# A change to a kernel

A Trainium2 kernel in raw Bass. Each change is traced through the code before it is run; then its result is given, and at the end why.

## The inputs

The reference program's inputs, by name, type and shape:

~~~text
x: float32 [4, 256, 256]
fside_BxSxS_0: float32 [4, 256, 256]
cond_512: float32 [4, 64]
L0_cond_w: float32 [256]
L0_cond_u: float32 [256]
L0_attn_Wq: float32 [2048, 256]
L0_attn_bq: float32 [2048]
L0_attn_Wk: float32 [512, 256]
L0_attn_bk: float32 [512]
L0_attn_Wv: float32 [512, 256]
L0_attn_bv: float32 [512]
L0_attn_Wo: float32 [256, 2048]
L0_attn_bo: float32 [256]
L0_attn_key_weights: float32 [32]
L0_cond2_w: float32 [256]
L0_cond2_u: float32 [256]
L0_ffn_gate_w: float32 [8, 256]
L0_ffn_w_gate: float32 [8, 256, 176]
L0_ffn_w_up: float32 [8, 256, 176]
L0_ffn_w_down: float32 [8, 176, 256]
L0_ffn_shgate_w: float32 [256]
L0_ffn_shw_gate: float32 [256, 352]
L0_ffn_shw_up: float32 [256, 352]
L0_ffn_shw_down: float32 [352, 256]
L1_cond_w: float32 [256]
L1_cond_u: float32 [256]
L1_attn_w1: float32 [320, 256]
L1_attn_b1: float32 [320]
L1_attn_conv_w: float32 [320, 320, 4]
L1_attn_conv_b: float32 [320]
L1_attn_wa: float32 [320, 320]
L1_attn_ba: float32 [320]
L1_attn_wx: float32 [320, 320]
L1_attn_bx: float32 [320]
L1_attn_lam: float32 [320]
L1_attn_w2: float32 [256, 320]
L1_attn_b2: float32 [256]
L1_cond2_w: float32 [256]
L1_cond2_u: float32 [256]
L1_ffn_wg: float32 [256, 8]
L1_ffn_fc1_w: float32 [8, 256, 1024]
L1_ffn_fc1_b: float32 [8, 1024]
L1_ffn_fc2_w: float32 [8, 1024, 256]
L1_ffn_fc2_b: float32 [8, 256]
L2_cond_w: float32 [256]
L2_cond_u: float32 [256]
L2_attn_Wq: float32 [256, 2048]
L2_attn_Wk: float32 [256, 2048]
L2_attn_Wv: float32 [256, 2048]
L2_attn_Wo: float32 [2048, 256]
L2_attn_bo: float32 [256]
L2_cond2_w: float32 [256]
L2_cond2_u: float32 [256]
L2_ffn_weight: float32 [256, 256]
L2_ffn_scale_weight: float32 [256]
L2_ffn_bias: float32 [256]
L3_cond_w: float32 [256]
L3_cond_u: float32 [256]
L3_attn_time_decay: float32 [256]
L3_attn_time_first: float32 [256]
L3_attn_time_mix_k: float32 [1, 1, 256]
L3_attn_time_mix_v: float32 [1, 1, 256]
L3_attn_time_mix_r: float32 [1, 1, 256]
L3_attn_Wk: float32 [256, 256]
L3_attn_Wv: float32 [256, 256]
L3_attn_Wr: float32 [256, 256]
L3_attn_Wo: float32 [256, 256]
L3_cond2_w: float32 [256]
L3_cond2_u: float32 [256]
L3_ffn_gate_w: float32 [8, 256]
L3_ffn_w_gate: float32 [8, 256, 176]
L3_ffn_w_up: float32 [8, 256, 176]
L3_ffn_w_down: float32 [8, 176, 256]
L3_ffn_sw_gate: float32 [256, 704]
L3_ffn_sw_up: float32 [256, 704]
L3_ffn_sw_down: float32 [704, 256]
L3_ffn_shared_gate_w: float32 [256, 1]
~~~

## The kernel

This version passes the check below. Parts that the changes do not touch are left out, as marked.

~~~python
from contextlib import ExitStack
import numpy as np
import concourse.bass as bass
from concourse import mybir
P = 128
NB, T, C = 4, 256, 256
NT = NB * T
CH = C // P
HALF = NT // 2
NL = 8
NP = CH * NB
TOGETHER = ((0,), (1,), (2,), (3,), (4,), (5, 6, 7))
HD = 64
L0_PAIRS, L0_GROUP = 4, 4
NE, EH = 8, 176
# ... lines 16 to 39 left out
class Steps:
    def __init__(self, eng, sem):
        self.eng, self.sem, self.base, self.n = eng, sem, 0, 0
    def mark(self, ins):
        self.n += 1
        return ins.then_inc(self.sem, 1)
    def wait(self):
        self.eng.wait_ge(self.sem, self.base + self.n)
# ... lines 48 to 56 left out
def build_program(nc, io):
    outer = ExitStack()
    def sem(name):
        return outer.enter_context(nc.semaphore(name))
    def keep(name, shape, dt=F32):
        return outer.enter_context(nc.sbuf_tensor(name, shape, dt))
# ... lines 63 to 76 left out
    ek, ekv = (scan_inputs.enter_context(nc.sbuf_tensor(n, [P, CH, NT], F32)) for n in ("ek", "ekv"))
# ... lines 78 to 83 left out
    xin_ready = sem("xin_ready")
# ... lines 85 to 88 left out
    dstep, astep, pstep = steps["dve"], steps["act"], steps["pool"]
    def need(eng, semaphore, count):
        if not isinstance(count, int) or count > 0:
            eng.wait_ge(semaphore, count)
# ... lines 93 to 96 left out
    def turn_of(l, i):
        group = next(g for g in TOGETHER if l in g)
        return NP * group[0] + len(group) * i + l - group[0]
    def piece_scan(dve, l, i, k, step):
# ... lines 101 to 104 left out
        kind, src = ((0, ekv), (1, ek))[(step - 1) // 2]
# ... lines 106 to 108 left out
        ins = dve.tensor_tensor_scan(scans[:, k, kind, 1, 0:T - 1][:, ::-1], part(src, i)[:, 1:T][:, ::-1],
                                     dec.to_broadcast([P, T - 1]), 0.0, ALU.add, ALU.mult)
# ... lines 111 to 113 left out
        for step in range(5):
            piece_scan(dve, l, i, k, step)
    def piece_act(act, l, i, k):
        act.wait_ge(uk_ready, turn_of(l, i) + 1)
        act.activation(terms[:, k, 1, :], uk[:, k, :], ACT.Exp).then_inc(euk_ready, 1)
    def piece_sum(pool, l, i, k, step):
        if step == 0:
            pool.wait_ge(euk_ready, turn_of(l, i) + 1)
            pool.wait_ge(scans_ready, turn_of(l, i) + 1)
            pstep.mark(pool.tensor_tensor(sums[:, k, :, :], scans[:, k, :, 0, :], scans[:, k, :, 1, :], ALU.add))
        elif step == 1:
            pstep.mark(pool.tensor_tensor(terms[:, k, 0, :], terms[:, k, 1, :], part(fside, i), ALU.mult))
        else:
            pstep.wait()
            pool.tensor_tensor(sums[:, k, :, :], sums[:, k, :, :], terms[:, k, :, :], ALU.add).then_inc(sums_ready, 1)
    def piece_pool(pool, l, i, k):
        for step in range(3):
            piece_sum(pool, l, i, k, step)
    PIECE_POOL_STEPS = 2
    def piece_quotient(dve, l, i, k, step):
        den = sums[:, k, 1, :]
        if step == 0:
            dve.wait_ge(sums_ready, turn_of(l, i) + 1)
            dstep.mark(dve.tensor_scalar(den, den, 1e-8, None, ALU.max))
        elif step == 1:
            dstep.wait()
            dstep.mark(dve.reciprocal(den, den))
        else:
            dstep.wait()
            dstep.mark(dve.tensor_tensor(part(mod[:, l % 3], i), sums[:, k, 0, :], den, ALU.mult))
    def piece_finish(dve, l, i, k):
        for step in range(3):
            piece_quotient(dve, l, i, k, step)
# ... lines 147 to 161 left out
    def condition_act(act, sig):
        for h in range(2):
            half = slice(h * HALF, (h + 1) * HALF)
            act.activation(sig[:, :, half], xT[:, :, half], ACT.Sigmoid).then_inc(sig_ready, 1)
    def condition_dve(dve, l, sig):
        dstep.wait()
        for b in range(NB):
            if b % 2 == 0:
                dve.wait_ge(sig_ready, 2 * l + b // 2 + 1)
            c = slice(b * T, (b + 1) * T)
            ins = dve.scalar_tensor_tensor(out=xin[:, :, c], in0=sig[:, :, c], scalar=gain[:, b:b + 1],
                                           in1=mod[:, l % 3, :, c], op0=ALU.mult, op1=ALU.mult)
            if b % 2:
# ... lines 175 to 180 stand in the diff
            small = st.enter_context(nc.sbuf_tensor("small", [P, 8 * NB], F32))
            wexp = st.enter_context(nc.sbuf_tensor("wexp", [P, 2, 2 * NL], F32))
            fmin = st.enter_context(nc.sbuf_tensor("fmin", [P, CH, NT], F32))
            s_vec, s_x, s_f, s_c, s_id = sem("ld_vecs"), sem("ld_x"), sem("ld_f"), sem("ld_cond"), sem("ld_ident")
            s_tfsum, s_tf, s_fmin, s_ek, s_wexp = (sem(n) for n in ("tf_sum", "tf", "f_min", "ek_rdy", "w_exp"))
            s_zero, s_ekv = sem("zeroed"), sem("ekv_rdy")
            block = st.enter_context(nc.Block())
            @block.sync
            def _(sp):
                sp.dma_start(fside[:, :, :], io["fT"]).then_inc(s_f, 16)
                sp.dma_start(vecs[:, :], io["vecs"]).then_inc(s_vec, 16)
# ... lines 192 to 197 stand in the diff
            def _(pool):
                pool.memset(scans[:, :, :, :, :], 0.0).then_inc(s_zero, 1)
                block_pool(pool, 0)
            @block.scalar
            def _(act):
                act.wait_ge(s_vec, 16)
                astep.link(act.activation(wexp[:, 0, :], vecs[:, 0:2 * NL], ACT.Exp))
                act.activation(wexp[:, 1, :], wexp[:, 0, :], ACT.Exp, scale=-1.0).then_inc(s_wexp, 1)
# ... lines 206 to 229 left out
                dve.wait_ge(s_zero, 1)
                block_dve(dve, 0)
    stage_first()
    def stage_l0_attn(l):
# ... lines 234 to 245 stand in the diff
            wo = sb("wo", [P, L0_GROUP, C])
# ... lines 247 to 253 stand in the diff
            qr = sb("qr", [P, 2, NT])
            probs = sb("probs", [P, 4, 768])
            stats = sb("stats", [P, 4, 16])
            probT = sb("probT", [P, 2, 2, 384])
            oT = sb("oT", [P, OT, NT])
            cols = sb("cols", [P, 32])
            ps_s = st.enter_context(nc.psum_tensor("ps_s", [P, 2, 1024], F32))
# ... lines 261 to 276 stand in the diff
            for c in range(L0_PAIRS):
                for u, what in SLOT.items():
                    n = c + 1 if u in NEXT else c
                    if n < L0_PAIRS and (n, what) not in order:
                        order[n, what] = len(order)
            def bank(n, what):
                return ps_o if n == 0 and order[n, what] in (1, 3, 5, 7) else ps_p
            def slot_item(c, u):
# ... lines 285 to 287 left out
                if n == L0_PAIRS or order[n, SLOT[u]] < len(START):
                    return None
                return n, SLOT[u]
            emptied, last = {}, (s["proj_evac"], len(START))
            for c in range(L0_PAIRS):
                for u in range(NU):
# ... lines 294 to 307 stand in the diff
            def prob(g):
                return (probs[:, g % 4, 0:512].rearrange("p (r t) -> p r t", r=2),
# ... lines 310 to 356 stand in the diff
                    rs = stats[:, g % 4, 12:16]
                    pool.tensor_tensor(p1, p1, rs[:, 0:2].unsqueeze(2).to_broadcast([P, 2, T]), ALU.mult)
# ... lines 359 to 382 stand in the diff
                    h = int(what[-1])
                    act.wait_ge(s["proj_done"], order[n, what] + 1)
                    ps = bank(n, what)[:, :]
# ... lines 386 to 402 stand in the diff
                        ins = act.activation(out, ps, ACT.Identity)
                    ins.then_inc(s["proj_evac"], 1)
                def exps(g):
                    act.wait_ge(s["max_ready"], g + 1)
                    for i in range(4):
                        src, dst = scores(g)[i // 2], prob(g)[i // 2]
                        ins = act.activation(dst[:, i % 2, :], src[:, i % 2, :], ACT.Exp,
                                             bias=stats[:, g % 4, 4 + i:5 + i], scale=-1.0,
                                             accum_out=stats[:, g % 4, 8 + i:9 + i])
                    ins.then_inc(s["exp_done"], 1)
                def pt_evac(g):
                    act.wait_ge(s["pt_ready"], g + 1)
                    act.activation(probT[:, g % 2, 1, :], ps_t[:, 1, 0:384], ACT.Identity).then_inc(s["pt_act"], 1)
# ... lines 416 to 422 stand in the diff
                                   bias=vec("bv", c)).then_inc(s["o_evac"], 1)
                condition_act(act, sig)
                for what in START:
                    evac(0, what)
# ... lines 427 to 458 stand in the diff
                        out = kr[:, n % 2, :, :].rearrange("p b t -> p (b t)")
                    else:
                        i = 4 * n + what
                        if i >= 2:
                            dve.wait_ge(s["s_ready"], NB * (i - 1))
                        out = qr[:, i % 2, :]
                    dve.tensor_tensor(out, t1[:, :], t2[:, :], ALU.add).then_inc(s["rope_done"], 1)
                def max_rows(g):
                    dve.wait_ge(s["s_ready"], g + 1)
# ... lines 468 to 471 left out
                    ins.then_inc(s["max_ready"], 1)
                def recip(g):
                    dve.wait_ge(s["exp_done"], g + 1)
                    dve.reciprocal(stats[:, g % 4, 12:16], stats[:, g % 4, 8:12]).then_inc(s["recip_ready"], 1)
# ... lines 476 to 483 stand in the diff
                four = VEC["kw"][0]
                dstep.link(dve.tensor_scalar(cols[:, 0:16], vecs[:, four:four + 16], HD ** -0.5, None, ALU.mult))
                four = VEC["bq"][0]
                dve.tensor_tensor(cols[:, 16:32], cols[:, 0:16], vecs[:, four:four + 16], ALU.mult).then_inc(s["cols_ready"], 1)
                condition_dve(dve, l, sig)
# ... lines 489 to 538 stand in the diff
                    h = int(what[-1])
                    i = order[n, what]
                    if i < len(START):
# ... lines 542 to 551 stand in the diff
                            for k in range(CH):
                                ins = pe.matmul(ps[:, t * P:(t + 1) * P],
                                                xin[:, k, h * HALF + t * P:h * HALF + t * P + P], wv[:, k, :],
                                                start=(k == 0), stop=(k == CH - 1))
                    else:
                        w = wk if what[0] == "k" else wq[:, int(what[1])]
                        for k in range(CH):
# ... lines 559 to 580 stand in the diff
                        for r in range(2):
                            h = slice(HD * r, HD * r + HD)
                            ins = pe.matmul(view[:, r, :], qr[h, (4 * c + m) % 2, b * T + tile * P:b * T + tile * P + P],
                                            kr[h, c % 2, b, 0:n], start=True, stop=True)
                    ins.then_inc(s["s_ready"], 1)
                def turn(g):
                    pe.wait_ge(s["norm_done"], g + 1)
                    need(pe, s["pt_dve"], g)
                    need(pe, s["pt_act"], g)
                    p1, p0 = prob(g)
                    for r in range(2):
                        pe.transpose(ps_t[:, r, 0:128], p0[:, r, :], ident[:, :])
                        pe.transpose(ps_t[:, r, 128:256], p1[:, r, 0:128], ident[:, :])
                        ins = pe.transpose(ps_t[:, r, 256:384], p1[:, r, 128:256], ident[:, :])
                    ins.then_inc(s["pt_ready"], 1)
                def weigh(g):
                    c, u = divmod(g, NU)
                    b = u % NB
                    if u == 0:
                        pe.wait_ge(s["proj_evac"], len(START) if c == 0 else order[c, "v1"] + 1)
                    pe.wait_ge(s["pt_dve"], g + 1)
                    pe.wait_ge(s["pt_act"], g + 1)
                    need(pe, s["o_evac"], g)
                    for key in range(2):
                        for r in range(2):
                            o = ps_o[64 * r:64 * r + 64, key * P:T]
                            ins = pe.matmul(o, vtok[:, c % 2, 2 * b + key, 64 * r:64 * r + 64],
# ... lines 608 to 637 stand in the diff
    def route_dve(dve, lt, one, rank, n):
        bc = lambda v: v.unsqueeze(2).to_broadcast([P, 8, NE])
        dstep.link(dve.tensor_reduce(one[:, 2, :], lt[:, 0, :, :], AX_X, ALU.max))
# ... lines 641 to 656 left out
    moe_sems = {n: sem("moe_" + n) for n in moe_names}
    moe_left = {n: 0 for n in moe_names}
    def stage_moe(l, name):
# ... lines 660 to 662 left out
        with ExitStack() as st:
            def sb(n, shape, dt=F32):
                return st.enter_context(nc.sbuf_tensor(name + n, shape, dt))
# ... lines 666 to 691 left out
            def _(sp):
                sp.dma_start(wgate[:, :, :], io[name + "_gate"]).then_inc(s["ld_gate"], 16)
                sp.dma_start(rank[:, :, :], io["rank"]).then_inc(s["ld_gate"], 16)
                for ch in range(NCH):
                    after(sp, "gu_lo", ch - 1)
                    sp.dma_start(wgu[:, ch % 2, :], io[name + "_w"][ch][:, 0:2 * C]).then_inc(s[f"gu{ch % 2}"], 16)
                    if ch < 2:
                        sp.dma_start(wdn[:, ch, :], io[name + "_w"][ch][:, 2 * C:3 * C]).then_inc(s[f"dn{ch}"], 16)
                for ch in range(2, NCH):
# ... lines 701 to 704 left out
                    sp.dma_start(wdn[:, ch % 2, :], io[name + "_w"][ch][:, 2 * C:3 * C]).then_inc(s[f"dn{ch % 2}"], 16)
            @block.gpsimd
            def _(pool):
                def weigh(ch, which):
                    after(pool, "prod_ready", 2 * ch + 2)
                    pool.tensor_tensor(hid[:, ch, :], hid[:, ch, :], rowsb[:, which, :], ALU.mult).then_inc(s["hid_ready"], 1)
# ... lines 711 to 719 left out
            def _(act):
# ... lines 721 to 724 left out
                def dn_split(ch):
# ... lines 726 to 732 left out
                    for h in range(2):
                        half = slice(h * HALF, (h + 1) * HALF)
# ... lines 735 to 767 left out
            def _(dve):
# ... lines 769 to 772 left out
                def dn_split(ch):
                    k = ch % 2
                    for h in range(2):
                        half = slice(h * HALF, (h + 1) * HALF)
# ... lines 777 to 906 left out
    def stage_l1_attn(l):
# ... lines 908 to 910 left out
        with ExitStack() as st:
            def sb(n, shape, dt=F32):
                return st.enter_context(nc.sbuf_tensor("R_" + n, shape, dt))
# ... lines 914 to 947 left out
            def _(act):
# ... lines 949 to 971 left out
                def gates(h, j):
                    dst, b = ((rec, "ba"), (inp, "bx"))[j]
# ... lines 974 to 1099 left out
    def stage_l1_ffn(l):
        HC = FF // P
        with ExitStack() as st:
            def sb(n, shape, dt=F32):
                return st.enter_context(nc.sbuf_tensor("E_" + n, shape, dt))
# ... lines 1105 to 1114 left out
            before = sb("before", [P, NE * 16])
# ... lines 1116 to 1193 left out
                def turned(g):
                    act.wait_ge(s["rows_turned"], g + 1)
                    act.activation(dT[:, 0, g * HALF:(g + 1) * HALF], ps[:, 6, :], ACT.Identity).then_inc(s["dT_act"], 1)
# ... lines 1197 to 1249 left out
                def turned(g):
                    dve.wait_ge(s["rows_turned"], g + 1)
                    dve.tensor_copy(dT[:, 1, g * HALF:(g + 1) * HALF], ps[:, 7, :]).then_inc(s["dT_dve"], 1)
# ... lines 1253 to 1310 left out
                def turn(g):
                    pe.wait_ge(s[f"rows{g}"], 64)
                    if g == 0:
                        pe.wait_ge(s["tok_ready"], 1)
                    else:
                        pe.wait_ge(s["dT_act"], g)
                        pe.wait_ge(s["dT_dve"], g)
                    for a in range(4):
                        for k in range(CH):
                            ins = pe.transpose(ps[:, 6 + k, a * P:(a + 1) * P], rows[:, 4 * g + a, k * P:(k + 1) * P], ident[:, :])
                    ins.then_inc(s["rows_turned"], 1)
# ... lines 1322 to 1358 left out
    def stage_l2_attn(l):
# ... lines 1360 to 1362 left out
        with ExitStack() as st:
            def sb(n, shape, dt=F32):
                return st.enter_context(nc.sbuf_tensor("K_" + n, shape, dt))
            sig = sb("sig", [P, CH, NT])
            wqkv = sb("wqkv", [P, 2, CH, 3 * P])
            wo = sb("wo", [P, 2, C])
# ... lines 1369 to 1381 left out
            ps_o = st.enter_context(nc.psum_tensor("K_ps_o", [P, 2, HALF], F32))
# ... lines 1383 to 1403 left out
            def _(pool):
                pstep.mark(pool.memset(kv[:, :, :, :], 0.0))
                pool.memset(vs[:, :, :, :, HD:HS], 1.0).then_inc(s["zeroed"], 1)
                def split(p, k, n):
                    pool.wait_ge(s["w_hi"], p + 1)
                    pool.tensor_tensor(wqkv_lo[:, k, :, :], wqkv[:, k, :, :], wqkv_hi[:, k, :, :],
                                       ALU.subtract).then_inc(s["w_lo"], 1)
# ... lines 1411 to 1423 left out
            def _(act):
                def split(p, k, n):
                    act.wait_ge(s[f"wqkv{k}"], 16 * n + 16)
                    need(act, s["kvp_done"], 4 * (p - 1))
                    act.activation(wqkv_hi[:, k, :, :], wqkv[:, k, :, :], ACT.Identity).then_inc(s["w_hi"], 1)
# ... lines 1429 to 1438 left out
                def step(n, j, i):
# ... lines 1440 to 1456 left out
                def turned(n, k):
                    act.wait_ge(s["t_done"], n + 1)
                    need(act, s["y_done"], 2 * (n - 1))
                    act.activation(oT_hi[:, k, :], ps_t[:, :], ACT.Identity).then_inc(s["t_evac"], 1)
# ... lines 1461 to 1465 left out
            def _(dve):
                def turned(n, k):
                    dve.wait_ge(s["t_evac"], n + 1)
                    dve.tensor_tensor(oT_lo[:, k, :], ps_t[:, :], oT_hi[:, k, :], ALU.subtract).then_inc(s["t_low"], 1)
# ... lines 1470 to 1481 left out
                def step(n, j, i):
# ... lines 1483 to 1514 left out
            def _(pe):
# ... lines 1516 to 1550 left out
                def turn(n):
                    pe.wait_ge(s["quot_ready"], n + 1)
                    need(pe, s["t_low"], n)
                    for t in range(4):
                        ins = pe.transpose(ps_t[:, t * P:(t + 1) * P], quot[:, t, :], ident[:, :])
                    ins.then_inc(s["t_done"], 1)
# ... lines 1557 to 1562 left out
                def step(n, j, i):
# ... lines 1564 to 1594 left out
    def stage_l2_ffn(l):
        with ExitStack() as st:
# ... lines 1597 to 1602 left out
            half = lambda h: slice(h * HALF, (h + 1) * HALF)
# ... lines 1604 to 1631 left out
    def stage_l3_attn(l):
        LOW = -1.0e38
        with ExitStack() as st:
            def sb(n, shape, dt=F32):
                return st.enter_context(nc.sbuf_tensor("V_" + n, shape, dt))
# ... lines 1637 to 1639 left out
            rest = sb("rest", [P, 8])
# ... lines 1641 to 1651 left out
            half = lambda h: slice(h * HALF, (h + 1) * HALF)
# ... lines 1653 to 1669 left out
            def _(act):
# ... lines 1671 to 1676 left out
                def evac(g):
                    dst, ch, h = (k, v, r)[g // 4], g // 2 % 2, g % 2
# ... lines 1679 to 1692 left out
            def _(dve):
# ... lines 1694 to 1707 left out
                for ch in range(CH):
# ... lines 1709 to 1714 left out
                    before, after = top[:, ch, :, 0:T], top[:, ch, :, 1:T + 1]
# ... lines 1716 to 1745 left out
                for g in range(4):
                    dve.wait_ge(s["done"], 12 + g + 1)
# ... lines 1748 to 1750 left out
            def _(pe):
                pe.wait_ge(s["ld_w"], 16)
                for g in range(16):
# ... lines 1754 to 1761 left out
                    for c in range(CH):
                        src = mixed[:, j, c, half(h)] if j < 3 else r[:, c, half(h)]
                        ins = pe.matmul(ps[:, g % 8, :], w[:, j, c, m * P:(m + 1) * P], src, start=(c == 0), stop=(c == CH - 1))
                    ins.then_inc(s["done"], 1)
    def stage_last():
        with ExitStack() as st:
            stored = sem("stored")
            block = st.enter_context(nc.Block())
            @block.sync
            def _(sp):
# ... lines 1772 to 1777 stand in the diff
    stage_l2_attn(4)
    scan_inputs.close()
    stage_l2_ffn(5)
# ... lines 1781 to 1792 left out
def columns(v, n):
    return chunks(v.reshape(-1), 0, n).T
def lay_out(i):
# ... lines 1796 to 1825 left out
    wo = i["L0_attn_Wo"].reshape(C, 4, 2, 4, HD).transpose(1, 2, 4, 3, 0).reshape(4, P, 1024)
# ... lines 1827 to 1845 left out
    half = cw[:, 2 * P:].reshape(2, P, R1)
# ... lines 1847 to 1866 left out
def kernel(**inputs):
# ... lines 1868 to 1871 left out
    io = {n: nc.dram_tensor(n + "_dram", a.shape, mybir.dt.from_np(a.dtype), kind="ExternalInput").ap()
          for n, a in arrays.items()}
    io["yT"] = nc.dram_tensor("yT_dram", (P, CH, NT), F32, kind="ExternalOutput").ap()
# ... lines 1875 to 1878 left out
~~~

## The check

Each version is built for the chip and then run in the instruction-level simulator with its race detector on. The run must end, and the outputs must be finite and agree with the reference within bounds. A version can fail by a data race, a semaphore race, a deadlock, NaN or inf, wrong values, a read of memory that it has not written, or a refusal by the build. The simulator fills memory that was never written with NaN and refuses most reads of bytes that still belong to an earlier tile. The race detector takes semaphore waits and drains, with what follows from them, as order. Queue order serves between TensorE's matmuls and transposes, except in the row-tile case below; on another engine it does not order a compute instruction's write after an earlier compute instruction's read, whatever the distance. It also counts as data races, when nothing orders them, two engines on one PSUM bank and 32-partition quadrant, reads included; two matmuls from different row tiles of one tiling mode into one bank and quadrant; and two Pool instructions in which different Q7 cores both read or both write the same 16 partitions, the cores being counted from each operand's start partition. A wait on an engine's compute instruction covers its earlier compute instructions. Most reads of SBUF or PSUM bytes last written under another tensor's name are refused, padding included.

## Change 1, to the kernel above

~~~diff
--- before.py
+++ after.py
@@ -175,6 +175,10 @@
                 ins.then_inc(xin_ready, 1)
     tok_dram = nc.dram_tensor("token_scratch", (NT, C), F32, kind="Internal").ap()
     eo_dram = nc.dram_tensor("expert_out_scratch", (SLOTS, C), F32, kind="Internal").ap()
+    l0_weights = ExitStack()
+    wkvq = l0_weights.enter_context(nc.sbuf_tensor("wkvq", [P, 512 + 1024], F32))
+    w_early, w_late = sem("w_kv_q0_q1"), sem("w_q2_q3")
+    EARLY = 1024
     def stage_first():
         with ExitStack() as st:
             crep = st.enter_context(nc.sbuf_tensor("crep", [P, NB, 64], F32))
@@ -192,6 +196,8 @@
                 sp.dma_start(crep[:, :, :], io["cond"]).then_inc(s_c, 16)
                 sp.dma_start(xT[:, :, :], io["xT"]).then_inc(s_x, 16)
                 sp.dma_start(ident[:, :], io["ident"]).then_inc(s_id, 16)
+                sp.dma_start(wkvq[:, 0:EARLY], io["w_l0a"][0][:, 0:EARLY]).then_inc(w_early, 16)
+                sp.dma_start(wkvq[:, EARLY:1536], io["w_l0a"][0][:, EARLY:1536]).then_inc(w_late, 16)
                 sp.wait_ge(s_x, 16)
                 sp.wait_ge(s_id, 16)
             @block.gpsimd
@@ -234,12 +240,11 @@
         NU = L0_GROUP * NB
         ALL = L0_PAIRS * NU
         LAST = L0_PAIRS - 1
-        OT = L0_GROUP + 1
+        OT = L0_GROUP + 2
         with ExitStack() as st:
             def sb(name, shape, dt=F32):
                 return st.enter_context(nc.sbuf_tensor(name, shape, dt))
             sig = sb("sigA", [P, CH, NT])
-            wkvq = sb("wkvq", [P, 512 + 1024])
             wk = wkvq[:, 0:256].rearrange("p (k f) -> p k f", k=CH)
             wv = wkvq[:, 256:512].rearrange("p (k f) -> p k f", k=CH)
             wq = wkvq[:, 512:1536].rearrange("p (m k f) -> p m k f", m=L0_GROUP, k=CH)
@@ -247,7 +252,7 @@
             rope = sb("rope", [P, 2, T])
             mask = sb("mask", [P, T])
             kraw, kswap = sb("kraw", [P, NT]), sb("kswap", [P, NT])
-            qraw, qswap = sb("qraw", [P, NT]), sb("qswap", [P, NT])
+            qraw, qswap = sb("qraw", [P, 2, NT]), sb("qswap", [P, 2, NT])
             t1, t2 = sb("t1", [P, NT]), sb("t2", [P, NT])
             kr = sb("kr", [P, 2, NB, T])
             vtok = sb("vtok", [P, 2, 2 * NB, P])
@@ -261,16 +266,18 @@
             ps_t = st.enter_context(nc.psum_tensor("ps_t", [P, 2, 512], F32))
             ps_p = st.enter_context(nc.psum_tensor("ps_p", [P, HALF], F32))
             ps_o = st.enter_context(nc.psum_tensor("ps_o", [P, HALF], F32))
-            names = ("w_kvq w_wo ld_rope proj_done proj_evac s_ready max_ready exp_done recip_ready norm_done "
-                     "pt_ready pt_dve pt_act o_ready o_evac wo_done wo_added rope_done t1_ready swap_k swap_q "
-                     "cols_ready").split()
+            names = ("w_wo ld_rope proj_done proj_evac s_ready max_ready exp_done recip_ready norm_done "
+                     "pt_ready pt_dve pt_act o_ready o_evac wo_done wo_added rope_done t1_ready swap_k swap_q_even "
+                     "swap_q_odd swap_k_first swap_q_first cols_ready").split()
             s = {n: sem("A_" + n) for n in names}
             block = st.enter_context(nc.Block())
-            START = ("k0", "k1", "q00", "q01", "v0", "v1", "q10", "q11")
-            SLOT = {0: "v1", 2: "q20", 3: "q21", 6: "q30", 7: "q31", 9: "k0", 10: "k1", 11: "q00", 12: "q01",
-                    13: "v0", 14: "q10", 15: "q11"}
-            WO_SLOT = {1: 0, 4: 1, 5: 2, 8: 3}
-            NEXT = (9, 10, 11, 12, 13, 14, 15)
+            START = ("k0", "q00", "k1", "q01", "v0", "v1", "q10", "q11")
+            SLOT = {0: "v0", 1: "v1", 2: "q20", 3: "q21", 6: "q30", 7: "q31", 8: "q00", 9: "q01", 10: "k0", 11: "k1",
+                    14: "q10", 15: "q11"}
+            NEXT = (8, 9, 10, 11, 14, 15)
+            LAST_PART = {12: 0, 13: 1, 14: 2, 15: 3}
+            def wo_slot(c, u):
+                return ({4: 0, 5: 1, 12: 2, 13: 3} if c < LAST else {4: 0, 5: 1, 8: 2, 9: 3}).get(u) if c else None
             order = {}
             for what in START:
                 order[0, what] = len(order)
@@ -294,14 +301,21 @@
                     if slot_item(c, u):
                         emptied[slot_item(c, u)] = last
                         last = (s["proj_evac"], order[slot_item(c, u)] + 1)
-                    elif c and u in WO_SLOT:
-                        emptied[c - 1, WO_SLOT[u]] = last
-                        last = (s["wo_added"], 4 * (c - 1) + WO_SLOT[u] + 1)
-            def rope_turn(n, what):
-                return 5 * n + (0 if what == "k" else 1 + what)
+                    elif wo_slot(c, u) is not None:
+                        emptied[c - 1, wo_slot(c, u)] = last
+                        last = (s["wo_added"], 4 * (c - 1) + wo_slot(c, u) + 1)
+                    elif c == LAST and u in LAST_PART:
+                        emptied[c, LAST_PART[u]] = last
+                        last = (s["wo_added"], 4 * c + LAST_PART[u] + 1)
+            def turned(n, what):
+                return 5 * n + {0: 3, "k": 4, 1: 5, 2: 6, 3: 7}[what]
+            def swap_q(i):
+                return s[("swap_q_even", "swap_q_odd")[i % 2]]
             heads = lambda x, n: x.rearrange("p (b t) -> p b t", b=n)
             cosb = rope[:, 0:1, :].to_broadcast([P, NB, T])
             sinb = rope[:, 1:2, :].to_broadcast([P, NB, T])
+            cos2 = rope[:, 0:1, :].to_broadcast([P, 2, T])
+            sin2 = rope[:, 1:2, :].to_broadcast([P, 2, T])
             def scores(g):
                 both = ps_s[:, g % 2, :].rearrange("p (r t) -> p r t", r=2)
                 return both[:, :, 0:T], both[:, :, T:T + P]
@@ -310,47 +324,56 @@
                         probs[:, g % 4, 512:768].rearrange("p (r t) -> p r t", r=2))
             @block.sync
             def _(sp):
-                def load_kvq(n):
-                    if n:
-                        sp.wait_ge(s["proj_done"], order[n - 1, "q31"] + 1)
-                    sp.dma_start(wkvq[:, :], io["w_l0a"][n][:, 0:1536]).then_inc(s["w_kvq"], 16)
+                def load_early(n):
+                    sp.wait_ge(s["proj_done"], order[n - 1, "v1"] + 1 if n > 1 else len(START))
+                    sp.dma_start(wkvq[:, 0:EARLY], io["w_l0a"][n][:, 0:EARLY]).then_inc(w_early, 16)
+                def load_late(n):
+                    sp.wait_ge(s["proj_done"], order[n - 1, "q31"] + 1)
+                    sp.dma_start(wkvq[:, EARLY:1536], io["w_l0a"][n][:, EARLY:1536]).then_inc(w_late, 16)
                 def load_wo(n):
                     need(sp, s["wo_done"], 4 * n)
                     sp.dma_start(wo[:, :, :].rearrange("p m n -> p (m n)"),
                                  io["w_l0a"][n][:, 1536:2560]).then_inc(s["w_wo"], 16)
-                def swap(n, what):
-                    last = "k1" if what == "k" else "q%d1" % what
-                    src, dst, done = (kraw, kswap, "swap_k") if what == "k" else (qraw, qswap, "swap_q")
-                    sp.wait_ge(s["proj_evac"], order[n, last] + 1)
+                def swap(n, what, columns=slice(0, NT), last=1, done=None):
+                    if what == "k":
+                        sp.wait_ge(s["proj_evac"], order[n, "k%d" % last] + 1)
+                        src, dst, done = kraw, kswap, done or s["swap_k"]
+                    else:
+                        i = 4 * n + what
+                        sp.wait_ge(s["proj_evac"], order[n, "q%d%d" % (what, last)] + 1)
+                        src, dst, done = qraw[:, i % 2, :], qswap[:, i % 2, :], done or swap_q(i)
                     for q in range(4):
-                        sp.dma_start(dst[32 * q:32 * q + 32, :], src[32 * (q ^ 1):32 * (q ^ 1) + 32, :]) \
-                            .then_inc(s[done], 16)
-                load_kvq(0)
+                        sp.dma_start(dst[32 * q:32 * q + 32, columns], src[32 * (q ^ 1):32 * (q ^ 1) + 32, columns]) \
+                            .then_inc(done, 16)
                 sp.dma_start(rope[:, :, :], io["rope"]).then_inc(s["ld_rope"], 16)
                 sp.dma_start(mask[:, :], io["mask"]).then_inc(s["ld_rope"], 16)
+                swap(0, "k", slice(0, HALF), 0, s["swap_k_first"])
+                swap(0, 0, slice(0, HALF), 0, s["swap_q_first"])
+                swap(0, "k", slice(HALF, NT), 1)
+                swap(0, 0, slice(HALF, NT), 1)
+                swap(0, 1)
                 load_wo(0)
-                swap(0, "k")
-                swap(0, 0)
-                swap(0, 1)
                 for c in range(L0_PAIRS):
+                    if c < LAST:
+                        load_early(c + 1)
                     swap(c, 2)
                     swap(c, 3)
                     if c < LAST:
-                        load_kvq(c + 1)
+                        load_late(c + 1)
+                        swap(c + 1, 0)
+                        swap(c + 1, "k")
                         if c:
                             load_wo(c)
-                        swap(c + 1, "k")
-                        swap(c + 1, 0)
                         swap(c + 1, 1)
                     else:
                         load_wo(c)
             @block.gpsimd
             def _(pool):
                 def rope_cos(n, what):
-                    src, last = (kraw, "k1") if what == "k" else (qraw, "q%d1" % what)
+                    src, last = (kraw[:, :], "k1") if what == "k" else (qraw[:, what % 2, :], "q%d1" % what)
                     pool.wait_ge(s["proj_evac"], order[n, last] + 1)
-                    need(pool, s["rope_done"], rope_turn(n, what))
-                    pool.tensor_tensor(heads(t1[:, :], NB), heads(src[:, :], NB), cosb, ALU.mult).then_inc(s["t1_ready"], 1)
+                    pool.wait_ge(s["rope_done"], turned(n, what) - 1)
+                    pool.tensor_tensor(heads(t1[:, :], NB), heads(src, NB), cosb, ALU.mult).then_inc(s["t1_ready"], 1)
                 def norm(g):
                     pool.wait_ge(s["recip_ready"], g + 1)
                     p1, p0 = prob(g)
@@ -359,24 +382,25 @@
                     pool.tensor_tensor(p0, p0, rs[:, 2:4].unsqueeze(2).to_broadcast([P, 2, P]),
                                        ALU.mult).then_inc(s["norm_done"], 1)
                 pool.wait_ge(s["ld_rope"], 32)
-                rope_cos(0, "k")
-                rope_cos(0, 0)
-                rope_cos(0, 1)
                 for c in range(L0_PAIRS):
                     for u in range(NU):
                         norm(c * NU + u)
-                        if u in (4, 5, 6):
-                            piece_sum(pool, l + 1, 2 * c, 0, u - 4)
-                        if u in (8, 9, 11):
-                            piece_sum(pool, l + 1, 2 * c + 1, 1, (8, 9, 11).index(u))
-                        if u in (3, 7):
-                            rope_cos(c, 2 + u // 4)
+                        if u == 3:
+                            piece_sum(pool, l + 1, 2 * c, 0, 0)
+                        if u == 5:
+                            piece_sum(pool, l + 1, 2 * c, 0, 1)
+                            piece_sum(pool, l + 1, 2 * c, 0, 2)
+                        if u == 11:
+                            piece_sum(pool, l + 1, 2 * c + 1, 1, 0)
+                        if u == 13:
+                            piece_sum(pool, l + 1, 2 * c + 1, 1, 1)
+                            piece_sum(pool, l + 1, 2 * c + 1, 1, 2)
+                        if u in (0, 4, 8):
+                            rope_cos(c, 1 + u // 4)
                         if c < LAST and u == 10:
+                            rope_cos(c + 1, 0)
+                        if c < LAST and u == 12:
                             rope_cos(c + 1, "k")
-                        if c < LAST and u == 12:
-                            rope_cos(c + 1, 0)
-                        if c < LAST and u == 15:
-                            rope_cos(c + 1, 1)
             @block.scalar
             def _(act):
                 def evac(n, what):
@@ -386,17 +410,15 @@
                     half = slice(h * HALF, (h + 1) * HALF)
                     if what[0] == "k":
                         if h == 0 and n:
-                            act.wait_ge(s["rope_done"], rope_turn(n - 1, "k") + 1)
+                            act.wait_ge(s["rope_done"], turned(n - 1, "k"))
                         ins = act.activation(kraw[:, half], ps, ACT.Identity, bias=vec("bk", n))
                     elif what[0] == "q":
-                        m = int(what[1])
-                        if h == 0 and (n, m) == (0, 0):
+                        i = 4 * n + int(what[1])
+                        if h == 0 and i == 0:
                             act.wait_ge(s["cols_ready"], 1)
-                        elif h == 0:
-                            before = (n, m - 1) if m else (n - 1, L0_GROUP - 1)
-                            act.wait_ge(s["rope_done"], rope_turn(*before) + 1)
-                        i = 4 * n + m
-                        ins = act.activation(qraw[:, half], ps, ACT.Identity, scale=cols[:, i:i + 1],
+                        elif h == 0 and i >= 2:
+                            act.wait_ge(s["rope_done"], turned(*divmod(i - 2, L0_GROUP)))
+                        ins = act.activation(qraw[:, i % 2, half], ps, ACT.Identity, scale=cols[:, i:i + 1],
                                              bias=cols[:, 16 + i:17 + i])
                     else:
                         out = vtok[:, n % 2, NB * h:NB * h + NB, :].rearrange("p a f -> p (a f)")
@@ -416,7 +438,7 @@
                 def o_evac(g):
                     c, u = divmod(g, NU)
                     group = c * L0_GROUP + u // NB
-                    if c and u // NB == 1 and u % NB in (0, 2):
+                    if c and u // NB == 2 and u % NB in (0, 2):
                         act.wait_ge(s["wo_done"], 4 * (c - 1) + 2 + u % NB)
                     act.wait_ge(s["o_ready"], g + 1)
                     act.activation(oT[:, group % OT, u % NB * T:(u % NB + 1) * T], ps_o[:, 0:T], ACT.Identity,
@@ -427,32 +449,54 @@
                 for c in range(L0_PAIRS):
                     for u in range(NU):
                         g = c * NU + u
+                        if g >= 5:
+                            o_evac(g - 5)
+                        if g >= 3:
+                            pt_evac(g - 3)
                         exps(g)
                         if slot_item(c, u):
                             evac(*slot_item(c, u))
-                        if u in (1, 6):
-                            piece_act(act, l + 1, 2 * c + u // 6, u // 6)
-                        if g >= 2:
-                            pt_evac(g - 2)
-                        if g >= 3:
-                            o_evac(g - 3)
-                pt_evac(ALL - 2)
-                o_evac(ALL - 3)
-                pt_evac(ALL - 1)
+                        if u in (1, 5):
+                            piece_act(act, l + 1, 2 * c + u // 5, u // 5)
+                for g in (ALL - 3, ALL - 2, ALL - 1):
+                    o_evac(g - 2)
+                    pt_evac(g)
                 o_evac(ALL - 2)
                 o_evac(ALL - 1)
                 next_sigmoid(act, l + 1)
             @block.vector
             def _(dve):
+                def rope_first(h, what, step):
+                    columns, k = slice(h * HALF, (h + 1) * HALF), what == "k"
+                    a, b = (t[:, 0:HALF] if k else t[:, HALF:NT] for t in (t1, t2))
+                    if step == 0:
+                        dve.wait_ge(s["proj_evac"], order[0, "k%d" % h if k else "q0%d" % h] + 1)
+                        need(dve, s["rope_done"], 2 * h)
+                        src = kraw[:, columns] if k else qraw[:, 0, columns]
+                        dstep.mark(dve.tensor_tensor(heads(a, 2), heads(src, 2), cos2, ALU.mult))
+                    elif step == 1:
+                        if h == 0:
+                            dve.wait_ge(s["swap_k_first"] if k else s["swap_q_first"], 64)
+                        else:
+                            dve.wait_ge(s["swap_k"] if k else swap_q(0), 64)
+                        src = kswap[:, columns] if k else qswap[:, 0, columns]
+                        dstep.mark(dve.tensor_tensor(heads(b, 2), heads(src, 2), sin2, ALU.mult))
+                    else:
+                        dstep.wait()
+                        out = kr[:, 0, 2 * h:2 * h + 2, :].rearrange("p b t -> p (b t)") if k else qr[:, 0, columns]
+                        dve.tensor_tensor(out, a, b, ALU.add).then_inc(s["rope_done"], 1)
                 def rope_sin(n, what):
-                    swapped, done = (kswap, "swap_k") if what == "k" else (qswap, "swap_q")
-                    need(dve, s["rope_done"], rope_turn(n, what))
-                    dve.wait_ge(s[done], 64 * (n + 1 if what == "k" else 4 * n + what + 1))
-                    dstep.mark(dve.tensor_tensor(heads(t2[:, :], NB), heads(swapped[:, :], NB), sinb, ALU.mult))
+                    swapped = kswap[:, :] if what == "k" else qswap[:, what % 2, :]
+                    dve.wait_ge(s["rope_done"], turned(n, what) - 1)
+                    if what == "k":
+                        dve.wait_ge(s["swap_k"], 64 * (n + 1))
+                    else:
+                        i = 4 * n + what
+                        dve.wait_ge(swap_q(i), 64 * (i // 2 + 1))
+                    dstep.mark(dve.tensor_tensor(heads(t2[:, :], NB), heads(swapped, NB), sinb, ALU.mult))
                 def rope_add(n, what):
-                    turn = rope_turn(n, what)
                     dstep.wait()
-                    dve.wait_ge(s["t1_ready"], turn + 1)
+                    dve.wait_ge(s["t1_ready"], turned(n, what) - 4)
                     if what == "k":
                         if n >= 2:
                             dve.wait_ge(s["s_ready"], NU * (n - 1))
@@ -476,8 +520,8 @@
                 def pt_evac(g):
                     dve.wait_ge(s["pt_ready"], g + 1)
                     dve.tensor_copy(probT[:, g % 2, 0, :], ps_t[:, 0, 0:384]).then_inc(s["pt_dve"], 1)
-                def wo_add(c, j, ps):
-                    dve.wait_ge(s["wo_done"], 4 * c + j + 1)
+                def wo_add(done, j, ps):
+                    dve.wait_ge(s["wo_done"], done)
                     half, ch = divmod(j, 2)
                     x = xT[:, ch, half * HALF:(half + 1) * HALF]
                     dve.tensor_tensor(x, x, ps, ALU.add).then_inc(s["wo_added"], 1)
@@ -489,50 +533,55 @@
                 for ch in range(CH):
                     dstep.link(dve.tensor_scalar(xT[:, ch, :], xT[:, ch, :], vec("bo0", ch), None, ALU.add))
                 dve.wait_ge(s["ld_rope"], 32)
-                rope_sin(0, "k")
-                rope_add(0, "k")
-                rope_sin(0, 0)
-                rope_add(0, 0)
+                for h, what, step in ((0, "k", 0), (0, 0, 0), (0, "k", 1), (0, "k", 2), (0, 0, 1), (0, 0, 2),
+                                      (1, "k", 0), (1, 0, 0)):
+                    rope_first(h, what, step)
                 for c in range(L0_PAIRS):
                     for u in range(NU):
                         g = c * NU + u
                         max_rows(g)
                         if g >= 1:
                             recip(g - 1)
-                        if g >= 2:
-                            pt_evac(g - 2)
-                        if u in WO_SLOT and c:
-                            wo_add(c - 1, WO_SLOT[u], ps_p[:, :])
-                        if u in (0, 4, 8):
+                        if g >= 3:
+                            pt_evac(g - 3)
+                        if g == 0:
+                            for what, step in (("k", 1), ("k", 2), (0, 1), (0, 2)):
+                                rope_first(1, what, step)
+                        if wo_slot(c, u) is not None:
+                            wo_add(4 * (c - 1) + wo_slot(c, u) + 1, wo_slot(c, u), ps_p[:, :])
+                        if c == LAST and u in LAST_PART:
+                            wo_add(4 * c + LAST_PART[u] + 1, LAST_PART[u], ps_p[:, :])
+                        if u in (1, 5, 9):
                             rope_sin(c, 1 + u // 4)
-                        if u in (1, 5, 9):
+                        if u in (2, 6, 10):
                             rope_add(c, 1 + u // 4)
                         if c < LAST and u == 11:
+                            rope_sin(c + 1, 0)
+                        if c < LAST and u == 12:
+                            rope_add(c + 1, 0)
+                        if c < LAST and u == 13:
                             rope_sin(c + 1, "k")
-                        if c < LAST and u == 12:
+                        if c < LAST and u == 14:
                             rope_add(c + 1, "k")
-                        if c < LAST and u == 13:
-                            rope_sin(c + 1, 0)
-                        if c < LAST and u == 14:
-                            rope_add(c + 1, 0)
-                        if u in (0, 2, 3):
-                            for step in ((0,), None, (1, 2), (3, 4))[u]:
+                        if u in (0, 3):
+                            for step in (0, 1, 2) if u == 0 else (3, 4):
                                 piece_scan(dve, l + 1, 2 * c, 0, step)
-                        if u in (5, 6, 7):
-                            for step in ((0,), (1, 2), (3, 4))[u - 5]:
+                        if u == 7:
+                            piece_quotient(dve, l + 1, 2 * c, 0, 0)
+                            piece_quotient(dve, l + 1, 2 * c, 0, 1)
+                        if u == 8:
+                            piece_quotient(dve, l + 1, 2 * c, 0, 2)
+                        if u in (4, 8, 10, 11):
+                            for step in {4: (0,), 8: (1, 2), 10: (3,), 11: (4,)}[u]:
                                 piece_scan(dve, l + 1, 2 * c + 1, 1, step)
-                        if u in (8, 10, 11):
-                            piece_quotient(dve, l + 1, 2 * c, 0, (8, 10, 11).index(u))
-                        if u == 14:
-                            piece_quotient(dve, l + 1, 2 * c + 1, 1, 0)
                         if u == 15:
-                            piece_quotient(dve, l + 1, 2 * c + 1, 1, 1)
-                            piece_quotient(dve, l + 1, 2 * c + 1, 1, 2)
+                            piece_finish(dve, l + 1, 2 * c + 1, 1)
+                pt_evac(ALL - 3)
                 recip(ALL - 1)
                 pt_evac(ALL - 2)
                 pt_evac(ALL - 1)
                 for j in range(4):
-                    wo_add(LAST, j, ps_s[:, j // 2, 512 * (j % 2):512 * (j % 2) + 512])
+                    wo_add(4 * L0_PAIRS + j + 1, j, ps_s[:, j // 2, 512 * (j % 2):512 * (j % 2) + 512])
             @block.tensor
             def _(pe):
                 def item(n, what):
@@ -542,10 +591,12 @@
                         need(pe, s["proj_evac"], i - 1)
                     else:
                         pe.wait_ge(*emptied[n, what])
-                    if i in (0, 1):
-                        pe.wait_ge(xin_ready, 2 * l + 1 + i)
-                    if n and what == "k0":
-                        pe.wait_ge(s["w_kvq"], 16 * n + 16)
+                    if i in (0, 2):
+                        pe.wait_ge(xin_ready, 2 * l + 1 + i // 2)
+                    if what == "q00":
+                        pe.wait_ge(w_early, 16 * n + 16)
+                    if what == "q20":
+                        pe.wait_ge(w_late, 16 * n + 16)
                     ps = bank(n, what)
                     if what[0] == "v":
                         for t in range(NB):
@@ -559,22 +610,20 @@
                             ins = pe.matmul(ps[:, :], w[:, k, :], xin[:, k, h * HALF:(h + 1) * HALF],
                                             start=(k == 0), stop=(k == CH - 1))
                     ins.then_inc(s["proj_done"], 1)
-                def out_part(c, j, ps):
+                def out_part(c, j, ps, groups=range(L0_GROUP)):
                     half, ch = divmod(j, 2)
-                    if j == 0:
-                        pe.wait_ge(s["w_wo"], 16 * c + 16)
-                    if j % 2 == 0:
-                        pe.wait_ge(s["o_evac"], NU * c + (NU - 2 if j == 0 else NU))
-                    for m in range(L0_GROUP):
+                    for m in groups:
                         ins = pe.matmul(ps, wo[:, m, ch * P:(ch + 1) * P],
                                         oT[:, (c * L0_GROUP + m) % OT, half * HALF:(half + 1) * HALF],
-                                        start=(m == 0), stop=(m == L0_GROUP - 1))
+                                        start=(m == groups[0]), stop=(m == groups[-1]))
                     ins.then_inc(s["wo_done"], 1)
                 def score(g):
                     c, u = divmod(g, NU)
                     m, b = divmod(u, NB)
-                    if b == 0:
-                        pe.wait_ge(s["rope_done"], rope_turn(c, m) + 1)
+                    if g in (0, 2):
+                        pe.wait_ge(s["rope_done"], g + 2)
+                    elif b == 0:
+                        pe.wait_ge(s["rope_done"], turned(c, m if m else "k"))
                     need(pe, s["exp_done"], g - 1)
                     for tile, view in zip((1, 0), scores(g)):
                         n = T if tile else P
@@ -608,30 +657,55 @@
                                             probT[:, g % 2, r, 0:256] if key == 0 else probT[:, g % 2, r, 256:384],
                                             start=(key == 0), stop=(key == 1), skip_group_check=True)
                     ins.then_inc(s["o_ready"], 1)
-                pe.wait_ge(s["w_kvq"], 16)
+                pe.wait_ge(w_early, 16)
                 for what in START:
                     item(0, what)
                 for c in range(L0_PAIRS):
                     for u in range(NU):
                         g = c * NU + u
                         score(g)
-                        if g >= 2:
-                            turn(g - 2)
+                        if g >= 3:
+                            turn(g - 3)
                         if slot_item(c, u):
                             item(*slot_item(c, u))
-                        if c and u in WO_SLOT:
-                            pe.wait_ge(*emptied[c - 1, WO_SLOT[u]])
-                            out_part(c - 1, WO_SLOT[u], ps_p[:, :])
-                        if g >= 3:
-                            weigh(g - 3)
+                        if wo_slot(c, u) is not None:
+                            j = wo_slot(c, u)
+                            if j == 0:
+                                pe.wait_ge(s["w_wo"], 16 * c)
+                            if j % 2 == 0:
+                                pe.wait_ge(s["o_evac"], NU * c - 2 + j)
+                            pe.wait_ge(*emptied[c - 1, j])
+                            out_part(c - 1, j, ps_p[:, :])
+                        if c == LAST and u in LAST_PART:
+                            j = LAST_PART[u]
+                            if j == 0:
+                                pe.wait_ge(s["w_wo"], 16 * c + 16)
+                            if j % 2 == 0:
+                                pe.wait_ge(s["o_evac"], NU * c + 6 + j)
+                            pe.wait_ge(*emptied[c, j])
+                            out_part(c, j, ps_p[:, :], (0, 1))
+                        if g >= 4:
+                            weigh(g - 4)
+                rest = [ps_s[:, j // 2, 512 * (j % 2):512 * (j % 2) + 512] for j in range(4)]
+                turn(ALL - 3)
+                weigh(ALL - 4)
                 turn(ALL - 2)
                 weigh(ALL - 3)
+                pe.wait_ge(s["exp_done"], ALL)
+                pe.wait_ge(s["o_evac"], ALL - 4)
+                for j in range(4):
+                    pe.matmul(rest[j], wo[:, 2, j % 2 * P:j % 2 * P + P],
+                              oT[:, (LAST * L0_GROUP + 2) % OT, j // 2 * HALF:j // 2 * HALF + HALF], start=True, stop=False)
                 turn(ALL - 1)
                 weigh(ALL - 2)
-                weigh(ALL - 1)
-                pe.wait_ge(s["exp_done"], ALL)
                 for j in range(4):
-                    out_part(LAST, j, ps_s[:, j // 2, 512 * (j % 2):512 * (j % 2) + 512])
+                    if j == 2:
+                        weigh(ALL - 1)
+                    if j % 2 == 0:
+                        pe.wait_ge(s["o_evac"], ALL - 2 + j)
+                    pe.matmul(rest[j], wo[:, 3, j % 2 * P:j % 2 * P + P],
+                              oT[:, (LAST * L0_GROUP + 3) % OT, j // 2 * HALF:j // 2 * HALF + HALF],
+                              start=False, stop=True).then_inc(s["wo_done"], 1)
     def route_act(act, lt, n):
         act.wait_ge(sub_ready, n)
         act.activation(lt[:, 1, :, :], lt[:, 1, :, :], ACT.Exp).then_inc(exp_ready, 1)
@@ -1772,6 +1846,7 @@
                 sp.dma_start(io["yT"], xT[:, :, :]).then_inc(stored, 16)
                 sp.wait_ge(stored, 16)
     stage_l0_attn(0)
+    l0_weights.close()
     stage_moe(1, "L0")
     stage_l1_attn(2)
     stage_l1_ffn(3)
~~~

### Trace

1. Hunks in order.
- H1: `wkvq` [P,1536] moves to `l0_weights`; new `w_early`, `w_late`.
- H2: `stage_first` loads both parts of `wkvq`.
- H3: `OT` 5→6.
- H4: `qraw`, `qswap` get two slots.
- H5: new swap semaphores; new `START`, `SLOT`, `NEXT`, `LAST_PART`, `wo_slot`.
- H6: `emptied` chain on `ps_p`; `turned`, `swap_q`, `cos2`, `sin2`.
- H7: SP: `load_early`, `load_late`, half swaps.
- H8: Pool: `rope_cos` and `piece_sum` moved.
- H9: ACT: `evac` waits, `o_evac` wait, lags 5 and 3.
- H10: DVE: `rope_first`, rope and piece slots, `wo_add`.
- H11: PE: weight waits, lags 3 and 4, split last projection.
- H12: `l0_weights.close()`.

2. `order`. START gives 0..7. For c=0, v0 and v1 exist already: q20=8, q21=9, q30=10, q31=11, then (1,q00)=12, q01=13, k0=14, k1=15, q10=16, q11=17; c=1 adds v0=18, v1=19, q20=20. This follows rising u. `bank`: orders 1,3,5,7 use `ps_o`; `need(proj_evac, i-1)` frees the bank used two items back. `xin_ready` at i=0 and i=2 matches k0 (half 0) and k1 (half 1).

3. Weights. EARLY covers wk, wv, wq[0], wq[1] (512+2×256=1024). `load_early(n)` waits for proj_done of (n-1,"v1"); readers (n-1,q11)=17 precede v1=19 on PE. For n=1 it waits 8. `load_late(n)` waits for q31. PE waits `w_early` at q00, the first item of pair n; `w_late` at q20. Semaphore order: the second `w_early` increment follows proj_done 8, after PE's wait for 16; the second `w_late` follows q31, after q20's wait. Both close.

4. `rope_done` sequence on DVE: k half 0 (1), q0 half 0 (2), k half 1 (3), q0 half 1 (4), then c=0: q1 at u=2 (5), q2 (6), q3 (7), (1,q0) at u=12 (8), (1,k) at u=14 (9). `turned` gives 5n+{3,4,5,6,7}: (1,0)=8, (1,k)=9, (1,1)=10. For n=0, turned(0,0)=3 although q0 finishes at 4, and turned(0,"k")=4 although k finishes at 3. The k label is conservative. The q0 label is one short.

5. Uses of turned(0,0). ACT `evac(0,"q20")`, i=2: `act.wait_ge(rope_done, turned(*divmod(0,4)))` = 3, then writes `qraw[:,0,0:HALF]`, and q21 writes the upper half. Readers of `qraw[:,0]`: DVE step 0 for h=0 and h=1, both before the add that gives 3, so covered. The swap DMAs read it too. Half 0: waited by `swap_q_first` 64 before count 2. Half 1: `swap(0,0,slice(HALF,NT),1)` is waited by DVE `swap_q(0)` 64 in step (0,1), which lies after count 3. Is q21's write ordered by another chain? ACT runs evac q21 at u=3, after `exps(3)`, which waits max_ready ≥4. `max_rows(3)` lies on DVE after the g==0 block, whose wait on `swap_q(0)` has passed. So that DMA read is ordered before the write. Closed by `exps`. `qswap[:,0]` overwritten by `swap(0,2)`: it waits for evac q21, after max_ready 4, which covers the DVE reads at g=0.

6. `t1_ready`: Pool order is (0,1),(0,2),(0,3),(1,0),(1,k),(1,1): counts 1..6. `turned-4`: 1,2,3,4,5,6. Match. `rope_cos(0,1)` waits rope_done 4, covering all `rope_first` reads of `t1`. Inside `rope_first`, h=1 step 0 waits rope_done 2 before rewriting both halves; step 1 for h=1 rewrites `t2` after that wait. Fine.

7. `swap_q` counts: 64·(i//2+1); i=0 even 64 (half 1 only), i=2 128, i=1 odd 64. Is the increment for i=2 ordered after the wait for 64? Through step 5's chain, yes. For i and i+2 later: evac of i+2 waits turned(i), after rope_sin(i). `swap_k`: 64 for half 1, then 128; evac(1,k0) waits turned(0,k)=4. Closed.

8. `score`. g=0 waits 2, g=2 waits 4 (batches 2,3). g=4 waits 5, made at DVE u=2. c≥1, u=0 waits turned(c,"k"), covering q0. `qr` slot reuse: `rope_add` waits s_ready NB·(i-1). (0,2) at u=6 needs 4; (1,0), i=4, at u=12 needs 12; DVE has passed max_rows(12). Reachable.

9. Deadlock on the first trips. ACT START evacs need only PE. DVE max_rows(0) needs score(0), needing rope_done 2. Pool norm(0) needs recip(0) at DVE u=1. DVE u=1 `rope_sin(0,1)` needs swap(0,1), needing evac 8: fine. rope_add(0,1) at u=2 needs Pool u=0. rope_sin(0,2) at u=5 needs swap after evac q21 (ACT u=3); SP passes `load_wo(0)` and `load_early(1)` freely. Pool rope_cos(0,2) at u=4 follows norm(4), recip(4) at DVE u=5; rope_add at u=6. Good. (1,0): evac u=9, Pool u=10 needs DVE u=11, add at u=12. (1,k): evac u=11, Pool u=12, add u=14. SP `load_wo(c)` for c=1 needs wo_done 4, PE c=1 u=13; `swap(2,1)` follows, needed at DVE c=2 u=1. For c=LAST wo_done 12 arrives at u=9; `w_wo` 64 is waited at u=12. No cycle.

10. Lags. ACT at g: o_evac(g-5) needs weigh(g-5), PE iteration g-1. PE weigh(g-4) needs o_evac count g-4, i.e. o_evac(g-5), ACT iteration g start; pt_evac(g-4) came earlier. `probs` slot g%4: `exps(g)` overwrites what turn(g-4) read; ACT pt_evac(g-3) just before waits pt_ready g-2, covering turn(g-4). For g=4 the same. `stats` slot: max_rows(g) writes while norm(g-4) reads columns 12:16; recip(g) rewrites those at DVE g+1, after pt_evac(g-3), which implies norm(g-3). Lines 468–471 are left out. `probT` slot g%2: pt_evac(g) overwrites what weigh(g-2) read; it waits pt_ready g+1; turn(g) is at PE iteration g+3, weigh(g-2) at g+2. Ordered. Tail: turn(61), weigh(60), turn(62), weigh(61), turn(63): weigh(59) in-loop precedes turn(61), weigh(60) precedes turn(62). Holds. `ps_t` banks 0/1 split DVE and ACT.

11. `oT`, six slots. out_part(c-1) at u=4 waits o_evac 16c-2 (group 3, batches 0,1), at u=12 16c; reachable as ACT gives count g-4 at iteration g: 16c at u=4. Group 4c+2 reuses slot of 4(c-1); o_evac waits wo_done 4(c-1)+2 (half 0) and +4 (half 1). o_evac(u=10) runs at ACT iteration 15; wo j=3 at PE u=13. Groups 4c, 4c+1 reuse slots of groups 4c-6, 4c-5, from pair c-2, covered earlier. Group 4c+3 follows the waits. LAST part: j=0 waits 54 (groups 0,1 half 0 need u≤5: 54); j=2 waits 56. At PE u=12 (g=60), ACT reaches 56. Correct.

12. Tail. Group 14 needs o_evac 60 = ALL-4. `rest[j]` are four separate 2 KiB banks of `ps_s`, each with one start; `exp_done` ALL covers ACT reads and, through max_ready, DVE reads. Group 15: j=0 waits 62, j=2 waits 64 after weigh(63). wo_done 17..20 match `wo_add`. ACT tail: o_evac(59), pt(61), o(60), pt(62), o(61), pt(63), o(62), o(63); in-loop last was 58. The two `wo_add` on one `xT` region (u=12..15, then tail) have no direct wait; are they ordered? LAST parts j≤2 via `emptied`→PE→wo_done. For j=3: wo_add at DVE u=15, then pt_evac(61) increments pt_dve, PE weigh(61) waits it, covering the earlier add; wo_done 20 follows. wo_add(c-1,j) to LAST part: chained by `emptied`. Closed.

13. Pieces. DVE scan piece 2c ends u=3; Pool step 0 at u=3 follows norm(3), recip at DVE u=4; fine. quotient u=7 needs Pool u=5. Slot 1: step 0 at u=4, act at ACT u=5, scans end u=11, Pool u=11, 13, finish u=15. Pool step 1 reads `terms` after step 0's `euk_ready` wait. Step 1 writes `terms[:,k,0]`, read by the previous step 2, ordered through later recip waits after quotient. Most of lines 101–113 are left out.

14. Space and release. Growth is 8+4 KiB; the total cannot be formed. `l0_weights` is opened after `scan_inputs` and closed before it, in stack order, provided nothing between allocates on `outer` (lines left out).

15. Weighing. Apart from the labels turned(0,0) and turned(0,"k") of step 4, every count matches; no cycle was found. The riskiest access is evac q21 into `qraw[:,0]` under the short turned(0,0)=3, closed by `act.wait_ge(s["max_ready"], g + 1)` in `exps(3)`. Space and piece reuse remain open. A pass is expected.

Verdict before the run: it passes the check (chance of passing: 66 in 100).

### Result

The version passed the check. It also gave the right result on a Trainium2 chip.

## Why change 1 passed

A near version failed with a data race:

~~~text
PsumBankConflict: PSUM bank conflict (core 0): PE WRITE(ps_o) and the earlier Activation READ(ps_o) both use PSUM bank 7, partitions 0-31, and nothing orders them: the earlier instruction is Activation instruction #49 and engine PE is only synchronized with Activation instructions through #44.
Prior Instruction I-751 : ACT Activation wait:S[A_o_ready]>=1 out=[dt.float32@oT_set:[[6144, 128], [1, 256]]] in=[dt.float32@ps_o_set:[[512, 128], [1, 256]], dt.float32@vecs_set+116:[[219, 128], [1, 1]], 1, 0] func=ActivationFunctionType.Identity  update:S[A_o_evac]++1
[cut]
~~~

From that version to this one:

~~~diff
--- before.py
+++ after.py
@@ -442,5 +442,5 @@
                         act.wait_ge(s["wo_done"], 4 * (c - 1) + 2 + u % NB)
                     act.wait_ge(s["o_ready"], g + 1)
-                    act.activation(oT[:, group % OT, u % NB * T:(u % NB + 1) * T], ps_o[:, g % 2 * T:g % 2 * T + T], ACT.Identity,
+                    act.activation(oT[:, group % OT, u % NB * T:(u % NB + 1) * T], ps_o[:, 0:T], ACT.Identity,
                                    bias=vec("bv", c)).then_inc(s["o_evac"], 1)
                 condition_act(act, sig)
@@ -450,4 +450,6 @@
                     for u in range(NU):
                         g = c * NU + u
+                        if g >= 5:
+                            o_evac(g - 5)
                         if g >= 3:
                             pt_evac(g - 3)
@@ -457,9 +459,8 @@
                         if u in (1, 5):
                             piece_act(act, l + 1, 2 * c + u // 5, u // 5)
-                        if g >= 4:
-                            o_evac(g - 4)
                 for g in (ALL - 3, ALL - 2, ALL - 1):
+                    o_evac(g - 2)
                     pt_evac(g)
-                    o_evac(g - 1)
+                o_evac(ALL - 2)
                 o_evac(ALL - 1)
                 next_sigmoid(act, l + 1)
@@ -649,8 +650,8 @@
                     pe.wait_ge(s["pt_dve"], g + 1)
                     pe.wait_ge(s["pt_act"], g + 1)
-                    need(pe, s["o_evac"], g - 1)
+                    need(pe, s["o_evac"], g)
                     for key in range(2):
                         for r in range(2):
-                            o = ps_o[64 * r:64 * r + 64, g % 2 * T + key * P:g % 2 * T + T]
+                            o = ps_o[64 * r:64 * r + 64, key * P:T]
                             ins = pe.matmul(o, vtok[:, c % 2, 2 * b + key, 64 * r:64 * r + 64],
                                             probT[:, g % 2, r, 0:256] if key == 0 else probT[:, g % 2, r, 256:384],
~~~

The tightest place is `ps_o`, shape `[P, HALF]` in F32: 512 values, one 2 KiB bank. PE writes it in `weigh(g)` and ACT reads it in `o_evac(g)`, and this change moves both lags. The guard is `need(pe, s["o_evac"], g)`: `weigh(g)` starts only after `o_evac(g - 1)` has completed. ACT issues `o_evac(g - 5)` first in iteration g, which gives count g-4, exactly what `weigh(g - 4)` asks for, so the wait can be met.

The near version alternated two 256-column halves, `g % 2 * T`, and relaxed the wait to `need(pe, s["o_evac"], g - 1)`. For g=1 the count is 0 and `need` emits nothing. The message names the earlier access, I-751, waiting `A_o_ready>=1`, which is `o_evac(0)` on columns 0:256. The PE write is cut from the message; it is likely `weigh(1)` on columns 256:512. The addresses differ, but both use bank 7, partitions 0-31.

The rule comes from the check, the message and the Trainium skill's page "PSUM — Partial Sum Buffer", which agree: two engines on one bank and quadrant collide even on disjoint columns, so the guard must go by bank. The near version on a chip: not run. This version ran correctly there.

The trace in hindsight. The forecast was right. Step 10 decided it: `weigh(g-4)` needs `o_evac` count g-4, reached at the start of ACT iteration g. It treated this as a count that can be met and never named the `ps_o` bank; step 15 ranked `qraw` as riskier. Step 11 is right in "16c at u=4": iteration g runs `o_evac(g - 5)`, giving count g-4 = 16c+u-4, so u=4 gives 16c. Its "from pair c-2" is right too: groups 4c-6 and 4c-5 are groups 2 and 3 of pair c-2. Its u=12 and u=13 for the projection of pair c-1 hold only for c < `LAST`; for c = `LAST`, `wo_slot` puts j=2 and j=3 at u=8 and u=9, where the count 16c has also been reached. Step 9 is false in "ACT START evacs need only PE": `evac(0, "q00")` also waits for `cols_ready`, which DVE posts before `condition_dve`, so no cycle follows. Steps 10, 13 and 14 rested on left-out lines; the pass settles space, release order and the piece reuse.

To carry over. When the lag between a PE write and an ACT or DVE read of a PSUM tile is changed, compute the tile's bytes per partition: two slots inside one 2 KiB bank that share a 32-partition quadrant are not a double buffer, so the writer must wait for the immediately preceding evacuation. Evaluate count-guarded waits such as `need` at the first trips, where a zero count emits no wait.
